# A change to a kernel

A Trainium2 kernel in raw Bass. Each change is traced through the code before it is run; then its result is given, and at the end why.

## The inputs

From the reference program:

~~~python
kernel_name = 'mk_conv_seq_d1_conv_nchw192_cba063'
_drawn_inputs = setup_inputs
def setup_inputs(seed: int = 0):
    np.random.seed(seed)
    _w = jnp.asarray
    def _rec_inputs():
        import jax
        import jax.numpy as jnp
        _gk = jax.random.key(seed)
        x = 7.572e-06 + 1 * jax.random.normal(jax.random.fold_in(_gk, 1), (16, 192, 56, 56), jnp.float32)
        return x
    x = _rec_inputs()
    def _L0_conv_setup():
        import jax, jax.numpy as jnp
        import numpy as np
        DIM = 192
        WIN = 7
        HEADS = 6
        SHIFT = 3
        HID = 4 * DIM
        def _ln(x, w, b, eps=1e-05):
            m = jnp.mean(x, axis=-1, keepdims=True)
            v = jnp.var(x, axis=-1, keepdims=True)
            return (x - m) * jax.lax.rsqrt(v + eps) * w + b
        key = jax.random.key(seed)
        ks = jax.random.split(key, 8)
        B, C, H, W = (16, DIM, 56, 56)
        s = lambda k, shape, fan: jax.random.normal(k, shape, jnp.float32) * (1.0 / np.sqrt(fan))
        return {'x': jax.random.normal(ks[0], (B, C, H, W), jnp.float32), 'norm1_w': jnp.ones((C,), jnp.float32), 'norm1_b': jnp.zeros((C,), jnp.float32), 'qkv_w': s(ks[1], (3 * C, C), C), 'qkv_b': jnp.zeros((3 * C,), jnp.float32), 'proj_w': s(ks[2], (C, C), C), 'proj_b': jnp.zeros((C,), jnp.float32), 'norm2_w': jnp.ones((C,), jnp.float32), 'norm2_b': jnp.zeros((C,), jnp.float32), 'fc1_w': s(ks[3], (HID, C), C), 'fc1_b': jnp.zeros((HID,), jnp.float32), 'fc2_w': s(ks[4], (C, HID), HID), 'fc2_b': jnp.zeros((C,), jnp.float32)}
    _L0_conv_all = _L0_conv_setup()
    _L0_conv_in = {k: v for k, v in _L0_conv_all.items() if k in ('norm1_w', 'norm1_b', 'qkv_w', 'qkv_b', 'proj_w', 'proj_b', 'norm2_w', 'norm2_b', 'fc1_w', 'fc1_b', 'fc2_w', 'fc2_b', )}
    del _L0_conv_all
    return {
        "x": x,
        "L0_conv_norm1_w": _L0_conv_in["norm1_w"],
        "L0_conv_norm1_b": _L0_conv_in["norm1_b"],
        "L0_conv_qkv_w": _L0_conv_in["qkv_w"],
        "L0_conv_qkv_b": _L0_conv_in["qkv_b"],
        "L0_conv_proj_w": _L0_conv_in["proj_w"],
        "L0_conv_proj_b": _L0_conv_in["proj_b"],
        "L0_conv_norm2_w": _L0_conv_in["norm2_w"],
        "L0_conv_norm2_b": _L0_conv_in["norm2_b"],
        "L0_conv_fc1_w": _L0_conv_in["fc1_w"],
        "L0_conv_fc1_b": _L0_conv_in["fc1_b"],
        "L0_conv_fc2_w": _L0_conv_in["fc2_w"],
        "L0_conv_fc2_b": _L0_conv_in["fc2_b"],
    }
def setup_inputs(seed=0):
    import zlib
    import numpy as np
    out = dict(_drawn_inputs(seed))
    spreads = {'L0_conv_norm1_w': (1.0, 0.2),
     'L0_conv_norm1_b': (0.0, 0.1),
     'L0_conv_qkv_b': (0.0, 0.1),
     'L0_conv_proj_b': (0.0, 0.1),
     'L0_conv_norm2_w': (1.0, 0.2),
     'L0_conv_norm2_b': (0.0, 0.1),
     'L0_conv_fc1_b': (0.0, 0.1),
     'L0_conv_fc2_b': (0.0, 0.1)}
    factors = {}
    for name, (base, spread) in spreads.items():
        noise = np.random.default_rng([zlib.crc32(name.encode()), seed]).standard_normal(out[name].shape)
        drawn = base * np.exp(spread * noise) if base else spread * noise
        out[name] = jnp.asarray(drawn.astype(out[name].dtype))
    for name, factor in factors.items():
        out[name] = (out[name] * factor).astype(out[name].dtype)
    return out
~~~

## The kernel

This version passes the check below. Parts that the changes do not touch are left out, as marked.

~~~python
import numpy as np
import concourse.bass as bass
from concourse import mybir
from contextlib import ExitStack
F32 = mybir.dt.float32
F32R = mybir.dt.float32r
ALU = mybir.AluOpType
ACT = mybir.ActivationFunctionType
AX = mybir.AxisListType
B, C, H, W = 16, 192, 56, 56
WIN, SHIFT, HEADS = 7, 3, 6
DH = C // HEADS
HID = 4 * C
N = WIN * WIN
NW = W // WIN
NE = N + N % 2
T = NW * N
UPB = H // WIN
UNITS = B * UPB
CM = 128
CR = C - CM
MT = HID // 128
HB = 3
PAIRS = NW // 2
TP = 2 * N
WP = 64
SP = WP + N
ROWS = [2, 2, 2, 1]
CHUNKS = [[W * r for r in ROWS], [TP] * PAIRS]
TM = max(CHUNKS[0])
SLOTS = UPB
AHEAD = SLOTS - 1
SCALE = float(DH) ** -0.5
EPS = 1e-5
PA = 4 * W - SHIFT
PB = T - SHIFT
SMALL = 16 * (12 + 6 + 3 + MT)
BANK_USES = [("x2", 0, 2), ("x2", 1, 3),
# ... lines 39 to 42 left out
BANK_OF = {(n, i): b for n, i, b in BANK_USES}
LAG = {"x1": 0, "vt": 1, "s": 2, "pt": 2, "o": 2, "ln2": 2, "x2": 3}
def use_before(name, part, t):
    b = BANK_OF[name, part]
    own = [(n, i) for n, i, bank in BANK_USES if bank == b]
    at = own.index((name, part))
    for back in range(1, 4 * len(own)):
        n, i = own[(at - back) % len(own)]
        v = t - (LAG[n] + (back - at + len(own) - 1) // len(own))
        if not isinstance(v, int) or 0 <= v < UNITS:
            return n, i, v
    return None
QKV_COLS = [(2 * C, CM), (2 * C + CM, CR), (0, CM), (C, CM), (CM, CR), (C + CM, CR)]
QKV_TILES = [(0, 128), (128, 64), (192, 128), (320, 128), (448, 128)]
QKV_READS = {4: 3, 3: 7, 2: 8}
QK_COPIES = 8
def nth(unit, per_unit, i):
    return unit * per_unit + (i + 1)
def swin_block_program(nc, x, n1w, n1b, qkv_wt, qkv_b, proj_wt, proj_b, n2w, n2b,
                       fc1_wt, fc1_b, fc2_wt, fc2_b, out):
    ctx = ExitStack()
    with ctx:
        def sb(name, shape, dt=F32):
            return ctx.enter_context(nc.sbuf_tensor(name, shape, dt))
        def sem(name):
            return ctx.enter_context(nc.semaphore(name))
        ident = sb("ident", [128, 128])
        half = sb("half", [128, PAIRS])
        eps = sb("eps", [128, PAIRS])
        NQ, NF = 3 * C, HID
        wq = [sb(f"wq_{p}", [128, NQ], F32R) for p in ("mh", "ml", "rh", "rl")]
        wp = [sb(f"wp_{p}", [128, C], F32R) for p in ("mh", "ml", "rh", "rl")]
        w1 = [sb(f"w1_{p}", [128, NF], F32R) for p in ("mh", "ml", "rh", "rl")]
        w2h = sb("w2h", [128, MT, C], F32R)
        w2l = sb("w2l", [128, MT, CM], F32R)
        w2r = sb("w2r", [128, MT, 128], F32R)
        bq = sb("bq", [128, 5])
        pb = sb("pb", [1, C])
        bp = sb("bp", [64, C], F32R)
        ones = sb("ones", [64, TP], F32R)
        b1 = sb("b1", [128, MT])
        b2 = sb("b2", [128, 2])
        raw_m = sb("raw_m", [128, NF])
        raw_r = sb("raw_r", [128, NF])
        raw_2 = sb("raw_2", [128, MT, C])
        scl_m = sb("scl_m", [128, NF])
        scl_r = sb("scl_r", [128, NF])
        nwb = sb("nwb", [128, 8])
        xt = sb("xt", [128, SLOTS, 2, T])
        st = [sb(f"st{i}", [TM, PAIRS, 6]) for i in range(2)]
        mv = [sb(f"mv{i}", [TM, PAIRS, 2]) for i in range(2)]
        ve = [sb(f"ve{i}", [TM, PAIRS]) for i in range(2)]
        rs = [sb(f"rs{i}", [TM, PAIRS]) for i in range(2)]
        xn = [sb(f"xn{i}", [TM, PAIRS, C]) for i in range(2)]
        x1 = [sb(f"x1_{p}", [128, NW, WP], F32R) for p in ("h", "l", "r")]
        x2 = [sb(f"x2_{p}", [128, T], F32R) for p in ("h", "l", "r")]
        qm = sb("qm", [128, T])
        km = sb("km", [128, NW, 4 * N])
        qr = sb("qr", [CR, T])
        kr = sb("kr", [CR, NW, 2 * N])
        vbd = sb("vbd", [128, NW, 3, WP])
        pr = sb("pr", [SP, PAIRS, HEADS * WP])
# ... lines 105 to 111 left out
        hl = sb("hl", [128, HB, T], F32R)
        yl = sb("yl", [CR, T])
        yr = sb("yr", [CR, T])
        att = ctx.enter_context(nc.psum_tensor("att", [128, 4, 512], F32))
        hid = [ctx.enter_context(nc.psum_tensor(f"hid{i}", [128, 512], F32)) for i in range(2)]
        yps = [ctx.enter_context(nc.psum_tensor(f"yps{i}", [128, 512], F32)) for i in range(2)]
        HI_LO = {"x1": [p[:, :, 0:N] for p in x1]}
        for name, parts in (("x2", x2), ("o", o)):
            HI_LO[name] = [p.rearrange("p (w n) -> p w n", w=NW) for p in parts]
        def bank(name, i):
            if name == "ln1":
                return yps[i][:, :]
            if name == "qkv":
                return hid[i == 3][:, :]
            return att[:, BANK_OF[name, i], :]
        s_raw = [sem(f"raw_loaded_{i}") for i in range(4)]
        s_small = sem("small_loaded")
# ... lines 129 to 137 left out
        s_pe = {n: sem(f"pe_{n}") for n in ("ln1", "x1", "qkv", "vt", "s", "pt", "o", "ln2", "x2", "fc1", "fc2")}
        s_stats = [sem(f"bn_stats_done_{i}") for i in range(2)]
        s_seen = sem("bn_stats_seen")
        s_mv = [sem(f"mean_var_done_{i}") for i in range(2)]
        s_ve = [sem(f"var_eps_done_{i}") for i in range(2)]
        s_rs = [sem(f"rstd_done_{i}") for i in range(2)]
        s_norm = [sem(f"normalised_{i}") for i in range(2)]
        s_hi = {n: sem(f"hi_{n}") for n in ("x1", "x2", "o")}
        s_lo = {n: sem(f"lo_{n}") for n in ("x1", "x2", "o")}
# ... lines 147 to 165 left out
        def runs(i):
            a = i * T + SHIFT * W + SHIFT
            b = a + PA
            body = [(a, PB, 0)] if i < UPB - 1 else [(a, PA, 0), (b % (H * W), PB - PA, PA)]
            return body + [(a - SHIFT, SHIFT, PB)]
        def transfers(i):
            return 16 * 2 * len(runs(i))
        def rows_by_window(ap, j):
            r0, n = sum(ROWS[:j]), ROWS[j]
            return ap.rearrange("p (w r c) -> p r w c", r=WIN, w=NW)[:, r0:r0 + n]
        def windows_by_row(ap, j):
            return ap.rearrange("p (r w c) -> p w r c", r=WIN, w=NW)[:, 2 * j:2 * j + 2]
        def last_read(name, i, v):
            if name in ("x1", "x2", "o"):
                return s_lo[name], v, 2, i
            if name == "ln2":
                return s_norm[1], v, PAIRS, 2 * i + 1
            return {"vt": (s_vbd, v, 2, i), "s": (s_sub, v, PAIRS, i), "pt": (s_ptc, v, PAIRS, i)}[name]
        def probs(j):
            return pr[:, j, :].rearrange("p (h m) -> p h m", h=HEADS)[:, :, 0:N]
        def by_window(ps):
            return ps.rearrange("p (w n) -> p w n", w=NW)
        def even(ps):
            return ps[:, 0:NW * NE].rearrange("p (w n) -> p w n", w=NW)
        def five(ps, w, c0, m, act):
            wmh, wml, wrh, wrl = w
            xh, xl, xrr = act
            nc.tensor.matmul(ps, wmh[:, c0:c0 + m], xh, start=True, stop=False)
            nc.tensor.matmul(ps, wml[:, c0:c0 + m], xh, start=False, stop=False)
            nc.tensor.matmul(ps, wmh[:, c0:c0 + m], xl, start=False, stop=False)
            nc.tensor.matmul(ps, wrh[:, c0:c0 + m], xrr, start=False, stop=False)
            return nc.tensor.matmul(ps, wrl[:, c0:c0 + m], xrr, start=False, stop=True)
        def five_tokens(ps, w, act, stop):
            wmh, wml, wrh, wrl = w
            xh, xl, xrr = act
            nc.tensor.matmul(ps, xh, wmh[:, 0:C], start=True, stop=False)
            nc.tensor.matmul(ps, xh, wml[:, 0:C], start=False, stop=False)
            nc.tensor.matmul(ps, xl, wmh[:, 0:C], start=False, stop=False)
            nc.tensor.matmul(ps, xrr, wrh[:, 0:C], start=False, stop=False)
            return nc.tensor.matmul(ps, xrr, wrl[:, 0:C], start=False, stop=stop)
        block = ctx.enter_context(nc.Block())
        @block.sync
        def _(sp):
            def load(b, i):
                if not (isinstance(b, int) and b == 0):
                    sp.wait_ge(s_st[i], b * transfers(i))
                for px, n, at in runs(i):
                    sp.dma_start(xt[:, i, 0, at:at + n], xf[b, 0:CM, px:px + n]).then_inc(s_x[i], 16)
                    sp.dma_start(xt[0:CR, i, 1, at:at + n], xf[b, CM:C, px:px + n]).then_inc(s_x[i], 16)
            def store(b, i):
                sp.wait_ge(s_ym, b * UPB + (i + 1))
                sp.wait_ge(s_or, b * UPB + (i + 1))
                for px, n, at in runs(i):
                    sp.dma_start(of[b, 0:CM, px:px + n], xt[:, i, 0, at:at + n]).then_inc(s_st[i], 16)
                    sp.dma_start(of[b, CM:C, px:px + n], xt[0:CR, i, 1, at:at + n]).then_inc(s_st[i], 16)
            for k, (vec, cols) in enumerate(((n1w, 0), (n1b, 2), (n2w, 4), (n2b, 6))):
                sp.dma_start(nwb[:, cols:cols + 1], vec[0:CM].rearrange("(p a) -> p a", a=1)).then_inc(s_small, 16)
                for h in range(2):
                    sp.dma_start(nwb[h * CR:(h + 1) * CR, cols + 1:cols + 2],
                                 vec[CM:C].rearrange("(p a) -> p a", a=1)).then_inc(s_small, 16)
            at = 0
            for c0, m in QKV_COLS:
                t, r = next((k, at - s) for k, (s, n) in enumerate(QKV_TILES) if s <= at < s + n)
                sp.dma_start(bq[r:r + m, t:t + 1], qkv_b[c0:c0 + m].rearrange("(p a) -> p a", a=1)).then_inc(s_small, 16)
                at += m
            sp.dma_start(b2[:, 0:1], fc2_b[0:CM].rearrange("(p a) -> p a", a=1)).then_inc(s_small, 16)
            sp.dma_start(b2[0:CR, 1:2], fc2_b[CM:C].rearrange("(p a) -> p a", a=1)).then_inc(s_small, 16)
            sp.dma_start(pb[:, :], proj_b.rearrange("(a c) -> a c", a=1)).then_inc(s_small, 16)
            for m in range(MT):
                sp.dma_start(b1[:, m:m + 1], fc1_b[m * 128:(m + 1) * 128].rearrange("(p a) -> p a", a=1)).then_inc(s_small, 16)
            at = 0
            for c0, m in QKV_COLS:
                sp.dma_start(raw_m[:, at:at + m], qkv_wt[0:CM, c0:c0 + m]).then_inc(s_raw[0], 16)
                for h in range(2):
                    sp.dma_start(raw_r[h * CR:(h + 1) * CR, at:at + m], qkv_wt[CM:C, c0:c0 + m]).then_inc(s_raw[0], 16)
                at += m
            sp.dma_start(raw_2[:, :, :], fc2_wt.rearrange("(m p) n -> p m n", p=128)).then_inc(s_raw[3], 16)
            for n, (wt, cols) in enumerate(((proj_wt, C), (fc1_wt, NF))):
                sp.wait_ge(s_rawfree, n + 1)
                sp.dma_start(raw_m[:, 0:cols], wt[0:CM, :]).then_inc(s_raw[n + 1], 16)
                for h in range(2):
                    sp.dma_start(raw_r[h * CR:(h + 1) * CR, 0:cols], wt[CM:C, :]).then_inc(s_raw[n + 1], 16)
            def image(b, following=True):
                for i in range(UPB):
                    store(b, i)
                    if i + AHEAD < UPB:
                        load(b, i + AHEAD)
                    elif following:
                        load(b + 1, i + AHEAD - UPB)
# ... lines 255 to 262 left out
        def steps(eng, step):
            for t in range(SLOTS):
                step(t, t, 0)
            with eng.Fori(1, UNITS // SLOTS) as it:
                for k in range(SLOTS):
                    step(it * SLOTS + k, k, it)
            for t in range(UNITS, UNITS + 4):
                step(t, t % SLOTS, t // SLOTS)
        def streams(t):
            return [not isinstance(t, int) or 0 <= t - lag < UNITS for lag in range(5)] + [t - lag for lag in range(1, 5)]
        @block.tensor
        def _(pe):
            pe.wait_ge(s_id, 2)
            pe.wait_ge(s_small, SMALL)
            def claim(name, parts, t):
                waits = []
                for i in parts:
                    use = use_before(name, i, t)
                    if use is not None:
                        done, v, per, n = last_read(*use)
                        if waits and waits[-1][0] is done:
                            n = max(n, waits.pop()[3])
                        waits.append((done, v, per, n))
                for done, v, per, n in waits:
                    pe.wait_ge(done, nth(v, per, n))
            pe.wait_ge(s_raw[0], 16 * 18)
            for t, (c0, m) in enumerate(QKV_TILES):
                nc.tensor.matmul(hid[0][0:m, t:t + 1], raw_m[:, c0:c0 + m], nwb[:, 2:3], start=True, stop=False)
                last = nc.tensor.matmul(hid[0][0:m, t:t + 1], raw_r[0:CR, c0:c0 + m], nwb[0:CR, 3:4], start=False, stop=True)
            last.then_inc(s_bias_mm, 1)
            pe.wait_ge(s_raw[2], 16 * 3)
            for m in range(MT):
                nc.tensor.matmul(hid[1][:, m:m + 1], raw_m[:, m * 128:(m + 1) * 128], nwb[:, 6:7], start=True, stop=False)
                last = nc.tensor.matmul(hid[1][:, m:m + 1], raw_r[0:CR, m * 128:(m + 1) * 128], nwb[0:CR, 7:8], start=False, stop=True)
            last.then_inc(s_bias_mm, 1)
            pe.wait_ge(s_zero, 1)
            pe.wait_ge(s_split, 4)
            pe.wait_ge(s_bias, 2)
            def to_tokens(tile_m, tile_r):
                for j, n in enumerate(CHUNKS[0]):
                    c, cc = j // 2, j % 2
                    at = sum(CHUNKS[0][:j])
                    ps = bank("ln1", c)[0:n, cc * C:(cc + 1) * C]
                    nc.tensor.transpose(ps[:, 0:CM], tile_m[:, at:at + n], ident[:, :])
                    last = nc.tensor.transpose(ps[:, CM:C], tile_r[:, at:at + n], ident[0:CR, 0:CR])
                    if cc == 1:
                        last.then_inc(s_pe["ln1"], 1)
            def project(t):
                for j in range(PAIRS):
                    c, cc = j // 2, j % 2
                    if cc == 0:
                        claim("ln2", (c,), t)
                    ps = bank("ln2", c)[0:TP, cc * C:(cc + 1) * C]
                    five_tokens(ps, wp, [p[:, TP * j:TP * j + TP] for p in o], False)
                    last = nc.tensor.matmul(ps, ones[:, :], bp[:, :], start=False, stop=True)
                    if cc == 1:
                        last.then_inc(s_pe["ln2"], 1)
            def to_channels(name, ln, t, v, place):
                claim(name, (0, 1), t)
                for g, (c0, m) in enumerate(((0, CM), (CM, CR))):
                    for j, n in enumerate(CHUNKS[ln]):
                        if g == 0 and j < 3 and name == "x1":
                            pe.wait_ge(s_norm[ln], nth(v, PAIRS, j + (j == 2)))
                        last = nc.tensor.transpose(place(bank(name, g)[0:m, 0:T], j), xn[ln][0:n, j, c0:c0 + m], ident[0:n, 0:n])
                    last.then_inc(s_pe[name], 1)
            def fc1(t, v, m):
                if m == 0:
                    pe.wait_ge(s_lo["x2"], nth(v, 2, 1))
                    if not isinstance(t, int) or t - 1 < UNITS:
                        pe.wait_ge(s_qkv, nth(t - 1, QK_COPIES, QK_COPIES - 1))
                if m >= 2 or (isinstance(t, int) and t - 1 >= UNITS):
                    pe.wait_ge(s_gelu, v * MT + (m - 1))
                five(hid[m % 2][:, 0:T], w1, m * 128, 128, [p[:, :] for p in x2]).then_inc(s_pe["fc1"], 1)
            def fc2(t, v, m):
                pe.wait_ge(s_hh, nth(v, MT, m))
                if m == 0 and (not isinstance(t, int) or t < UNITS):
                    pe.wait_ge(s_norm[0], nth(t, PAIRS, PAIRS - 1))
                elif m == 0:
                    pe.wait_ge(s_yr, v)
                a, z = m == 0, m == MT - 1
                b = m % HB
                ym, yx = yps[0][:, 0:T], yps[1][:, 0:T]
                nc.tensor.matmul(ym, w2h[:, m, 0:CM], hh[:, b, :], start=a, stop=False)
                nc.tensor.matmul(ym, w2l[:, m, :], hh[:, b, :], start=False, stop=False)
                nc.tensor.matmul(yx, w2r[:, m, :], hh[:, b, :], start=a, stop=z, skip_group_check=True)
                if m < MT - 1:
                    pe.wait_ge(s_hl, nth(v, MT - 1, m))
                else:
                    pe.wait_ge(s_hl_last, nth(v, 1, 0))
                nc.tensor.matmul(ym, w2h[:, m, 0:CM], hl[:, b, :], start=False, stop=z)
                nc.tensor.matmul(yx[0:CR], w2h[:, m, CM:C], hl[:, b, :], start=False, stop=z,
                                 skip_group_check=True).then_inc(s_pe["fc2"], 1)
            def scores(t, v, j):
                claim("s", (j,), t)
                for wi in range(2):
                    w = 2 * j + wi
                    rows = bank("s", j)[WP * wi:WP * wi + N, :]
                    nc.tensor.matmul(rows[:, 0:4 * N], qm[:, N * w:N * w + N], km[:, w, :], start=True, stop=True)
                    last = nc.tensor.matmul(rows[:, 4 * N:6 * N], qr[:, N * w:N * w + N], kr[:, w, :], start=True, stop=True)
                last.then_inc(s_pe["s"], 1)
            def probs_t(t, v, j):
                claim("pt", (j,), t)
                pe.wait_ge(s_prob, nth(v, PAIRS, j))
                for p in range(3):
                    last = nc.tensor.transpose(bank("pt", j)[0:SP, 128 * p:128 * p + SP],
                                               pr[:, j, 2 * WP * p:2 * WP * p + SP], ident[0:SP, 0:SP])
                last.then_inc(s_pe["pt"], 1)
            def weighted(t, v, j):
                if j == 0:
                    pe.wait_ge(s_vbd, nth(v, 2, 1))
                    claim("o", (0, 1), t)
                pe.wait_ge(s_ptc, nth(v, PAIRS, j))
                for wi in range(2):
                    w = 2 * j + wi
                    for p in range(3):
                        ps = bank("o", p // 2)[WP * (p % 2):WP * (p % 2) + WP, N * w:N * w + N]
                        last = nc.tensor.matmul(ps, vbd[0:SP, w, p, :], pt[:, j % 2, p, WP * wi:WP * wi + N],
                                                start=True, stop=True)
                if j == PAIRS - 1:
                    last.then_inc(s_pe["o"], 1)
            def qkv(t, tile):
                c0, m = QKV_TILES[tile]
                if tile == 4 and (not isinstance(t, int) or t >= 4):
                    pe.wait_ge(s_gelu, nth(t - 4, MT, MT - 1))
                elif tile == 2:
                    pe.wait_ge(s_qkv, nth(t - 1, QK_COPIES, QKV_READS[4] - 1))
                five(even(bank("qkv", tile)[0:m]), wq, c0, m, [p[:, :, 0:NE] for p in x1]).then_inc(s_pe["qkv"], 1)
            def values(t):
                for j in range(PAIRS):
                    c, cc = j // 2, j % 2
                    if cc == 0:
                        claim("vt", (c,), t)
                    pairs = [p[:, 2 * j:2 * j + 2, :].rearrange("p w n -> p (w n)") for p in x1]
                    last = five_tokens(bank("vt", c)[:, cc * C:(cc + 1) * C], wq, pairs, True)
                    if cc == 1:
                        last.then_inc(s_pe["vt"], 1)
            def step(t, k, it):
                W_, X, Y, Z, E, x, y, z, e = streams(t)
                if E:
                    fc2(t, e, 3)
                if Z:
                    to_channels("x2", 1, t, z, windows_by_row)
                if Y:
                    pe.wait_ge(s_qkv, nth(y, QK_COPIES, QK_COPIES - 1))
                    scores(t, y, 0)
                    scores(t, y, 1)
                if E:
                    fc2(t, e, 4)
                if Y:
                    scores(t, y, 2)
                    scores(t, y, 3)
                if X:
                    pe.wait_ge(s_lo["x1"], nth(x, 2, 1))
                    qkv(t, 4)
                    qkv(t, 3)
                if E:
                    fc2(t, e, 5)
                if Y:
                    probs_t(t, y, 0)
                    probs_t(t, y, 1)
                if X:
                    qkv(t, 2)
                if Y:
                    weighted(t, y, 0)
                    probs_t(t, y, 2)
                    weighted(t, y, 1)
                    probs_t(t, y, 3)
                if W_:
                    pe.wait_ge(s_x[k], (it + 1) * transfers(k))
                    if E:
                        pe.wait_ge(s_yr, nth(e, 1, 0))
                    to_tokens(xt[:, k, 0, :], xt[0:CR, k, 1, :])
                if Y:
                    weighted(t, y, 2)
                    weighted(t, y, 3)
                if X:
                    values(t)
                if Z:
                    fc1(t, z, 0)
                    fc1(t, z, 1)
                if Y:
                    pe.wait_ge(s_lo["o"], nth(y, 2, 1))
                    project(t)
                if Z:
                    fc2(t, z, 0)
                    fc1(t, z, 2)
                    fc2(t, z, 1)
                    fc1(t, z, 3)
                if W_:
                    to_channels("x1", 0, t, t, rows_by_window)
                if Z:
                    fc2(t, z, 2)
                    fc1(t, z, 4)
                    fc1(t, z, 5)
            steps(pe, step)
        @block.scalar
        def _(act):
            act.wait_ge(s_zero, 1)
            act.wait_ge(s_bias, 2)
            def copy(dst, src, done):
                nc.scalar.activation(dst, src, ACT.Copy).then_inc(done, 1)
            def biased(dst, src, bias, done):
                return nc.scalar.activation(dst, src, ACT.Identity, bias=bias).then_inc(done, 1)
            def hi_parts(name, v, signals):
                for i, (dst, m) in enumerate(((0, CM), (2, CR))):
                    if i < signals:
                        act.wait_ge(s_pe[name], nth(v, signals, i))
                    src = by_window(bank(name, i)[0:m, 0:T])
                    if name == "o":
                        biased(HI_LO[name][dst][0:m], src, bq[0:m, i:i + 1], s_hi[name])
                    else:
                        copy(HI_LO[name][dst][0:m], src, s_hi[name])
            def gelu(v, m):
                act.wait_ge(s_pe["fc1"], nth(v, MT, m))
                for dst, done in ((hh, s_hh), (hf, s_gelu)):
                    nc.scalar.activation(dst[:, m % HB, :], hid[m % 2][:, 0:T], ACT.Gelu, bias=b1[:, m:m + 1]).then_inc(done, 1)
            def y_low(v):
                act.wait_ge(s_pe["fc2"], nth(v, MT, MT - 1))
                copy(yl[:, :], yps[1][CR:128, 0:T], s_ylo)
            def exps(v, j):
                act.wait_ge(s_sub, nth(v, PAIRS, j))
                nc.scalar.activation(probs(j), probs(j), ACT.Exp, scale=SCALE).then_inc(s_exp, 1)
            def pt_copy(v, j):
                act.wait_ge(s_pe["pt"], nth(v, PAIRS, j))
                src = bank("pt", j)[0:SP, 0:384].rearrange("p (a m) -> p a m", a=3)[:, :, 0:SP]
                copy(pt[:, j % 2, :, 0:SP], src, s_ptc)
# ... lines 489 to 494 left out
            def qkv_out(v, i, tile):
                act.wait_ge(s_pe["qkv"], nth(v, 3, i))
                for dst, r, m in places[tile]:
                    biased(dst, even(bank("qkv", tile)[r:r + m])[:, :, 0:N], bq[r:r + m, tile:tile + 1], s_qkv)
            def step(t, k, it):
                W_, X, Y, Z, E, x, y, z, e = streams(t)
                if Z:
                    hi_parts("x2", z, 2)
                if Y:
                    exps(y, 0)
                    exps(y, 1)
                if Y:
                    exps(y, 2)
                if X:
                    qkv_out(x, 0, 4)
                if Y:
                    exps(y, 3)
                    pt_copy(y, 0)
                    pt_copy(y, 1)
                if E:
                    y_low(e)
                if X:
                    qkv_out(x, 1, 3)
                if Y:
                    pt_copy(y, 2)
                    pt_copy(y, 3)
                if X:
                    qkv_out(x, 2, 2)
                if Y:
                    hi_parts("o", y, 1)
                if Z:
                    gelu(z, 0)
                    gelu(z, 1)
                if Z:
                    gelu(z, 2)
                    gelu(z, 3)
                if W_:
                    hi_parts("x1", t, 2)
                if Z:
                    gelu(z, 4)
                    gelu(z, 5)
            steps(act, step)
        @block.vector
        def _(dve):
            for t in (*x1, bp):
                nc.vector.memset(t[:].bitcast(F32), 0.0)
            for t in (km, kr, vbd, pr, pt, mv[0], mv[1]):
                nc.vector.memset(t[:], 0.0)
            nc.vector.memset(ones[:, :].bitcast(F32), 1.0)
            nc.vector.memset(att[:, :, :], 0.0).then_inc(s_zero, 1)
            scaled = 1
            dve.wait_ge(s_small, SMALL)
            dve.wait_ge(s_zero, 1)
            nc.vector.tensor_copy(bp[0:1, :], pb[:, :]).then_inc(s_scaled, 1)
            dve.wait_ge(s_scaled, scaled)
            nc.vector.tensor_tensor(bp[32:33, :], pb[:, :], bp[0:1, :].bitcast(F32), ALU.subtract)
            for n, (w, cols, nw) in enumerate(((wq, NQ, 0), (wp, C, None), (w1, NF, 4))):
                dve.wait_ge(s_raw[n], 16 * (18 if n == 0 else 3))
                sm_, sr_ = raw_m, raw_r
                if nw is not None:
                    if n:
                        dve.wait_ge(s_split, n)
                    nc.vector.tensor_scalar(scl_m[:, 0:cols], raw_m[:, 0:cols], nwb[:, nw:nw + 1], None, ALU.mult).then_inc(s_scaled, 1)
                    nc.vector.tensor_scalar(scl_r[:, 0:cols], raw_r[:, 0:cols], nwb[:, nw + 1:nw + 2], None, ALU.mult).then_inc(s_scaled, 1)
                    scaled += 2
                    dve.wait_ge(s_scaled, scaled)
# ... lines 561 to 565 left out
                nc.vector.tensor_tensor(w[1][:, :], sm_[:, 0:cols], w[0][:, :].bitcast(F32), ALU.subtract)
                nc.vector.tensor_tensor(w[3][:, :], sr_[:, 0:cols], w[2][:, :].bitcast(F32), ALU.subtract).then_inc(s_split, 1)
                if n < 2:
                    if n == 0:
# ... lines 570 to 573 left out
            nc.vector.tensor_copy(w2h[:, :, :], raw_2[:, :, :]).then_inc(s_scaled, 1)
            nc.vector.tensor_copy(w2r[:, :, 0:CR], raw_2[:, :, CM:C]).then_inc(s_scaled, 1)
            dve.wait_ge(s_scaled, scaled + 2)
            nc.vector.tensor_tensor(w2l[:, :, :], raw_2[:, :, 0:CM], w2h[:, :, 0:CM].bitcast(F32), ALU.subtract)
            nc.vector.tensor_tensor(w2r[:, :, CR:128], raw_2[:, :, CM:C], w2r[:, :, 0:CR].bitcast(F32), ALU.subtract).then_inc(s_split, 1)
            dve.wait_ge(s_bias_mm, 1)
            for t, (c0, m) in enumerate(QKV_TILES):
                last = nc.vector.tensor_tensor(bq[0:m, t:t + 1], bq[0:m, t:t + 1], hid[0][0:m, t:t + 1], ALU.add)
            last.then_inc(s_bias, 1)
            dve.wait_ge(s_bias_mm, 2)
            nc.vector.tensor_tensor(b1[:, :], b1[:, :], hid[1][:, 0:MT], ALU.add).then_inc(s_bias, 1)
            def norm_stats(ln, name, s):
                for j, n in enumerate(CHUNKS[ln]):
                    c, cc = j // 2, j % 2
                    if cc == 0:
                        dve.wait_ge(s_pe[name], nth(s, 2, c))
                    nc.vector.bn_stats(st[ln][0:n, j, :], bank(name, c)[0:n, cc * C:(cc + 1) * C]).then_inc(s_stats[ln], 1)
                dve.wait_ge(s_stats[ln], nth(s, PAIRS, PAIRS - 1))
                dve.sem_inc(s_seen, 1)
                for j, n in enumerate(CHUNKS[ln]):
                    nc.vector.bn_aggr(mv[ln][0:n, j, :], st[ln][0:n, j, :]).then_inc(s_mv[ln], 1)
            def normalise(ln, name, s, first, end):
                dve.wait_ge(s_rs[ln], nth(s, 1, 0))
                for j in range(first, end):
                    n = CHUNKS[ln][j]
                    c, cc = j // 2, j % 2
                    nc.vector.tensor_scalar(xn[ln][0:n, j, :], bank(name, c)[0:n, cc * C:(cc + 1) * C], mv[ln][0:n, j, 0:1],
                                            rs[ln][0:n, j:j + 1], ALU.subtract, ALU.mult).then_inc(s_norm[ln], 1)
            def lo_parts(name, v):
                xh, xl, xrr = HI_LO[name]
                dve.wait_ge(s_hi[name], nth(v, 2, 0))
                for i, (lo, m, hi) in enumerate(((xl, CM, xh), (xrr[CR:128], CR, xrr[0:CR]))):
                    if i:
                        dve.wait_ge(s_hi[name], nth(v, 2, 1))
                    src = by_window(bank(name, i)[0:m, 0:T])
                    if name == "o":
                        nc.vector.scalar_tensor_tensor(out=lo, in0=src, scalar=bq[0:m, i:i + 1], in1=hi.bitcast(F32),
                                                       op0=ALU.add, op1=ALU.subtract).then_inc(s_lo[name], 1)
                    else:
                        nc.vector.tensor_tensor(lo, src, hi.bitcast(F32), ALU.subtract).then_inc(s_lo[name], 1)
            def hidden_lo(v, m):
                dve.wait_ge(s_gelu, nth(v, MT, m))
                b = m % HB
                nc.vector.tensor_tensor(hl[:, b, :], hf[:, b, :], hh[:, b, :].bitcast(F32), ALU.subtract).then_inc(s_hl, 1)
            def finish(v, k):
                dve.wait_ge(s_pe["fc2"], nth(v, MT, MT - 1))
                nc.vector.scalar_tensor_tensor(out=xt[:, k, 0, :], in0=yps[0][:, 0:T], scalar=b2[:, 0:1],
                                               in1=xt[:, k, 0, :], op0=ALU.add, op1=ALU.add).then_inc(s_ym, 1)
                dve.wait_ge(s_ylo, nth(v, 1, 0))
                if not (isinstance(v, int) and v == 0):
                    dve.wait_ge(s_or, v)
                nc.vector.scalar_tensor_tensor(out=yr[:, :], in0=yps[1][0:CR, 0:T], scalar=b2[0:CR, 1:2],
                                               in1=yl[:, :], op0=ALU.add, op1=ALU.add).then_inc(s_yr, 1)
            def shift(v, j):
                dve.wait_ge(s_pe["s"], nth(v, PAIRS, j))
                sc = bank("s", j)[0:SP, 0:HEADS * N].rearrange("p (h m) -> p h m", m=N)
                nc.vector.reduce_max(mx[:, j, :], sc, AX.X).then_inc(s_mx, 1)
                dve.wait_ge(s_mx, nth(v, PAIRS, j))
                most = mx[:, j, :].unsqueeze(2).to_broadcast([SP, HEADS, N])
                nc.vector.tensor_tensor(probs(j), sc, most, ALU.subtract).then_inc(s_sub, 1)
            def sums(v, j):
                dve.wait_ge(s_exp, nth(v, PAIRS, j))
                nc.vector.reduce_sum(sm[:, j, :], probs(j), AX.X).then_inc(s_sum, 1)
                dve.wait_ge(s_sum, nth(v, PAIRS, j))
                nc.vector.reciprocal(rc[:, j, :], sm[:, j, :]).then_inc(s_rec, 1)
            def v_blocks(s, c):
                dve.wait_ge(s_pe["vt"], nth(s, 2, c))
                src = bank("vt", c)[:, 0:2 * C].rearrange("p (j a d) -> p j a d", j=2, a=3)
                dst = vbd[:, 4 * c:4 * c + 4, :, :].rearrange("p (j w) a d -> p w j a d", w=2)
                for wi in range(2):
                    for e in range(2):
                        last = nc.vector.tensor_copy(dst[WP * e:WP * e + WP, wi, :, :, DH * e:DH * e + DH],
                                                     src[WP * wi:WP * wi + WP, :, :, DH * e:DH * e + DH])
                last.then_inc(s_vbd, 1)
            def step(t, k, it):
                W_, X, Y, Z, E, x, y, z, e = streams(t)
                if Z:
                    lo_parts("x2", z)
                if Y:
                    shift(y, 0)
                    shift(y, 1)
                    sums(y, 0)
                    shift(y, 2)
                    sums(y, 1)
                    shift(y, 3)
                    sums(y, 2)
                    sums(y, 3)
                if E:
                    finish(e, (k - 4) % SLOTS)
                if W_:
                    norm_stats(0, "ln1", t)
                if X:
                    v_blocks(x, 0)
                if Y:
                    lo_parts("o", y)
                if W_:
                    normalise(0, "ln1", t, 0, PAIRS)
                if X:
                    v_blocks(x, 1)
                if Z:
                    hidden_lo(z, 0)
                    hidden_lo(z, 1)
                if Y:
                    norm_stats(1, "ln2", y)
                if Z:
                    hidden_lo(z, 2)
                if Y:
                    normalise(1, "ln2", y, 0, 2)
                if Z:
                    hidden_lo(z, 3)
                if Y:
                    normalise(1, "ln2", y, 2, PAIRS)
                if W_:
                    lo_parts("x1", t)
                if Z:
                    hidden_lo(z, 4)
            steps(dve, step)
        @block.gpsimd
        def _(pool):
            nc.gpsimd.memset(ident[:, :], 0.0).then_inc(s_id, 1)
            nc.gpsimd.memset(half[:, :], -0.5).then_inc(s_ve[0], 1)
            nc.gpsimd.memset(eps[:, :], EPS).then_inc(s_ve[0], 1)
            pool.wait_ge(s_id, 1)
            nc.gpsimd.affine_select(out=ident[:, :], in_=ident[:, :], compare_op=ALU.not_equal, fill=1.0,
                                    base=0, pattern=[[-1, 128]], channel_multiplier=1).then_inc(s_id, 1)
            pool.wait_ge(s_ve[0], 2)
            def rstd(ln, s):
                pool.wait_ge(s_mv[ln], nth(s, PAIRS, PAIRS - 1))
                n = max(CHUNKS[ln])
                nc.gpsimd.tensor_tensor(ve[ln][0:n, :], mv[ln][0:n, :, 1], eps[0:n, :], ALU.add).then_inc(s_ve[ln], 1)
                pool.wait_ge(s_ve[ln], nth(s, 1, 0) + (2 if ln == 0 else 0))
                nc.gpsimd.tensor_tensor(rs[ln][0:n, :], ve[ln][0:n, :], half[0:n, 0:PAIRS], ALU.pow).then_inc(s_rs[ln], 1)
            def hidden_lo_last(v):
                pool.wait_ge(s_gelu, nth(v, MT, MT - 1))
                b = (MT - 1) % HB
                nc.gpsimd.tensor_tensor(hl[:, b, :], hf[:, b, :], hh[:, b, :].bitcast(F32), ALU.subtract).then_inc(s_hl_last, 1)
            def residual(v, k):
                pool.wait_ge(s_yr, nth(v, 1, 0))
                nc.gpsimd.tensor_tensor(xt[0:CR, k, 1, :], yr[:, :], xt[0:CR, k, 1, :], ALU.add).then_inc(s_or, 1)
            def step(t, k, it):
                W_, X, Y, Z, E, x, y, z, e = streams(t)
                if E:
                    hidden_lo_last(e)
                if Y:
                    for j in range(PAIRS):
                        pool.wait_ge(s_rec, nth(y, PAIRS, j))
                        each = rc[:, j, :].unsqueeze(2).to_broadcast([SP, HEADS, N])
                        nc.gpsimd.tensor_tensor(probs(j), probs(j), each, ALU.mult).then_inc(s_prob, 1)
                if E:
                    residual(e, (k - 4) % SLOTS)
                if W_:
                    rstd(0, t)
                if Y:
                    rstd(1, y)
            steps(pool, step)
def kernel(x, L0_conv_norm1_w, L0_conv_norm1_b, L0_conv_qkv_w, L0_conv_qkv_b, L0_conv_proj_w, L0_conv_proj_b,
# ... lines 730 to 742 left out
    for name, a in given.items():
        a = np.ascontiguousarray(a)
        arrays[f"in_{name}"] = a
        args.append(nc.dram_tensor(f"in_{name}", a.shape, mybir.dt.from_np(a.dtype), kind="ExternalInput").ap())
    args.append(nc.dram_tensor("out", (B, C, H, W), F32, kind="ExternalOutput").ap())
# ... lines 748 to 750 left out
~~~

## The check

Each version is built for the chip and then run in the instruction-level simulator with its race detector on. The run must end, and the outputs must be finite and agree with the reference within bounds. A version can fail by a data race, a semaphore race, a deadlock, NaN or inf, wrong values, a read of memory that it has not written, or a refusal by the build. The simulator fills memory that was never written with NaN and refuses most reads of bytes that still belong to an earlier tile. The race detector takes semaphore waits and drains, with what follows from them, as order. Queue order serves between TensorE's matmuls and transposes, except in the row-tile case below; on another engine it does not order a compute instruction's write after an earlier compute instruction's read, whatever the distance. It also counts as data races, when nothing orders them, two engines on one PSUM bank and 32-partition quadrant, reads included; two matmuls from different row tiles of one tiling mode into one bank and quadrant; and two Pool instructions in which different Q7 cores both read or both write the same 16 partitions, the cores being counted from each operand's start partition. A wait on an engine's compute instruction covers its earlier compute instructions. Most reads of SBUF or PSUM bytes last written under another tensor's name are refused, padding included.

## Change 1, to the kernel above

~~~diff
--- before.py
+++ after.py
@@ -25,9 +25,7 @@
 TP = 2 * N
 WP = 64
 SP = WP + N
-ROWS = [2, 2, 2, 1]
-CHUNKS = [[W * r for r in ROWS], [TP] * PAIRS]
-TM = max(CHUNKS[0])
+LN_PITCH = {"ln1": 256, "ln2": C}
 SLOTS = UPB
 AHEAD = SLOTS - 1
 SCALE = float(DH) ** -0.5
@@ -78,8 +76,8 @@
         w2r = sb("w2r", [128, MT, 128], F32R)
         bq = sb("bq", [128, 5])
         pb = sb("pb", [1, C])
-        bp = sb("bp", [64, C], F32R)
-        ones = sb("ones", [64, TP], F32R)
+        bp = sb("bp", [128, C], F32R)
+        ones = sb("ones", [128, TP], F32R)
         b1 = sb("b1", [128, MT])
         b2 = sb("b2", [128, 2])
         raw_m = sb("raw_m", [128, NF])
@@ -89,11 +87,11 @@
         scl_r = sb("scl_r", [128, NF])
         nwb = sb("nwb", [128, 8])
         xt = sb("xt", [128, SLOTS, 2, T])
-        st = [sb(f"st{i}", [TM, PAIRS, 6]) for i in range(2)]
-        mv = [sb(f"mv{i}", [TM, PAIRS, 2]) for i in range(2)]
-        ve = [sb(f"ve{i}", [TM, PAIRS]) for i in range(2)]
-        rs = [sb(f"rs{i}", [TM, PAIRS]) for i in range(2)]
-        xn = [sb(f"xn{i}", [TM, PAIRS, C]) for i in range(2)]
+        st = [sb(f"st{i}", [TP, PAIRS, 6]) for i in range(2)]
+        mv = [sb(f"mv{i}", [TP, PAIRS, 2]) for i in range(2)]
+        ve = [sb(f"ve{i}", [TP, PAIRS]) for i in range(2)]
+        rs = [sb(f"rs{i}", [TP, PAIRS]) for i in range(2)]
+        xn = [sb(f"xn{i}", [TP, PAIRS, C]) for i in range(2)]
         x1 = [sb(f"x1_{p}", [128, NW, WP], F32R) for p in ("h", "l", "r")]
         x2 = [sb(f"x2_{p}", [128, T], F32R) for p in ("h", "l", "r")]
         qm = sb("qm", [128, T])
@@ -170,9 +168,11 @@
             return body + [(a - SHIFT, SHIFT, PB)]
         def transfers(i):
             return 16 * 2 * len(runs(i))
-        def rows_by_window(ap, j):
-            r0, n = sum(ROWS[:j]), ROWS[j]
-            return ap.rearrange("p (w r c) -> p r w c", r=WIN, w=NW)[:, r0:r0 + n]
+        def by_pair(ap, j):
+            return ap[:, TP * j:TP * j + TP]
+        def ln_chunk(name, j):
+            at = j % 2 * LN_PITCH[name]
+            return bank(name, j // 2)[0:TP, at:at + C]
         def windows_by_row(ap, j):
             return ap.rearrange("p (r w c) -> p w r c", r=WIN, w=NW)[:, 2 * j:2 * j + 2]
         def last_read(name, i, v):
@@ -298,21 +298,20 @@
             pe.wait_ge(s_zero, 1)
             pe.wait_ge(s_split, 4)
             pe.wait_ge(s_bias, 2)
-            def to_tokens(tile_m, tile_r):
-                for j, n in enumerate(CHUNKS[0]):
-                    c, cc = j // 2, j % 2
-                    at = sum(CHUNKS[0][:j])
-                    ps = bank("ln1", c)[0:n, cc * C:(cc + 1) * C]
-                    nc.tensor.transpose(ps[:, 0:CM], tile_m[:, at:at + n], ident[:, :])
-                    last = nc.tensor.transpose(ps[:, CM:C], tile_r[:, at:at + n], ident[0:CR, 0:CR])
-                    if cc == 1:
+            def to_tokens(k):
+                for j in range(PAIRS):
+                    c, at = j // 2, j % 2 * LN_PITCH["ln1"]
+                    for g in range(2):
+                        ps = bank("ln1", c)[0:TP, at + CM * g:at + CM * g + 128]
+                        last = nc.tensor.transpose(ps, windows_by_row(xt[:, k, g, :], j), ident[:, :])
+                    if j % 2 == 1:
                         last.then_inc(s_pe["ln1"], 1)
             def project(t):
                 for j in range(PAIRS):
                     c, cc = j // 2, j % 2
                     if cc == 0:
                         claim("ln2", (c,), t)
-                    ps = bank("ln2", c)[0:TP, cc * C:(cc + 1) * C]
+                    ps = ln_chunk("ln2", j)
                     five_tokens(ps, wp, [p[:, TP * j:TP * j + TP] for p in o], False)
                     last = nc.tensor.matmul(ps, ones[:, :], bp[:, :], start=False, stop=True)
                     if cc == 1:
@@ -320,10 +319,10 @@
             def to_channels(name, ln, t, v, place):
                 claim(name, (0, 1), t)
                 for g, (c0, m) in enumerate(((0, CM), (CM, CR))):
-                    for j, n in enumerate(CHUNKS[ln]):
-                        if g == 0 and j < 3 and name == "x1":
-                            pe.wait_ge(s_norm[ln], nth(v, PAIRS, j + (j == 2)))
-                        last = nc.tensor.transpose(place(bank(name, g)[0:m, 0:T], j), xn[ln][0:n, j, c0:c0 + m], ident[0:n, 0:n])
+                    for j in range(PAIRS):
+                        if g == 0 and name == "x1":
+                            pe.wait_ge(s_norm[ln], nth(v, PAIRS, j))
+                        last = nc.tensor.transpose(place(bank(name, g)[0:m, 0:T], j), xn[ln][:, j, c0:c0 + m], ident[0:TP, 0:TP])
                     last.then_inc(s_pe[name], 1)
             def fc1(t, v, m):
                 if m == 0:
@@ -392,8 +391,8 @@
                     c, cc = j // 2, j % 2
                     if cc == 0:
                         claim("vt", (c,), t)
-                    pairs = [p[:, 2 * j:2 * j + 2, :].rearrange("p w n -> p (w n)") for p in x1]
-                    last = five_tokens(bank("vt", c)[:, cc * C:(cc + 1) * C], wq, pairs, True)
+                    pairs = [p[:, 2 * j:2 * j + 2, :].rearrange("p w n -> p (w n)")[:, 0:WP + N] for p in x1]
+                    last = five_tokens(bank("vt", c)[0:WP + N, cc * C:(cc + 1) * C], wq, pairs, True)
                     if cc == 1:
                         last.then_inc(s_pe["vt"], 1)
             def step(t, k, it):
@@ -431,7 +430,7 @@
                     pe.wait_ge(s_x[k], (it + 1) * transfers(k))
                     if E:
                         pe.wait_ge(s_yr, nth(e, 1, 0))
-                    to_tokens(xt[:, k, 0, :], xt[0:CR, k, 1, :])
+                    to_tokens(k)
                 if Y:
                     weighted(t, y, 2)
                     weighted(t, y, 3)
@@ -449,7 +448,7 @@
                     fc2(t, z, 1)
                     fc1(t, z, 3)
                 if W_:
-                    to_channels("x1", 0, t, t, rows_by_window)
+                    to_channels("x1", 0, t, t, by_pair)
                 if Z:
                     fc2(t, z, 2)
                     fc1(t, z, 4)
@@ -541,6 +540,7 @@
             for t in (km, kr, vbd, pr, pt, mv[0], mv[1]):
                 nc.vector.memset(t[:], 0.0)
             nc.vector.memset(ones[:, :].bitcast(F32), 1.0)
+            nc.vector.memset(xt[CR:128, :, 1, :], 0.0)
             nc.vector.memset(att[:, :, :], 0.0).then_inc(s_zero, 1)
             scaled = 1
             dve.wait_ge(s_small, SMALL)
@@ -583,22 +583,19 @@
             dve.wait_ge(s_bias_mm, 2)
             nc.vector.tensor_tensor(b1[:, :], b1[:, :], hid[1][:, 0:MT], ALU.add).then_inc(s_bias, 1)
             def norm_stats(ln, name, s):
-                for j, n in enumerate(CHUNKS[ln]):
-                    c, cc = j // 2, j % 2
-                    if cc == 0:
-                        dve.wait_ge(s_pe[name], nth(s, 2, c))
-                    nc.vector.bn_stats(st[ln][0:n, j, :], bank(name, c)[0:n, cc * C:(cc + 1) * C]).then_inc(s_stats[ln], 1)
+                for j in range(PAIRS):
+                    if j % 2 == 0:
+                        dve.wait_ge(s_pe[name], nth(s, 2, j // 2))
+                    nc.vector.bn_stats(st[ln][:, j, :], ln_chunk(name, j)).then_inc(s_stats[ln], 1)
                 dve.wait_ge(s_stats[ln], nth(s, PAIRS, PAIRS - 1))
                 dve.sem_inc(s_seen, 1)
-                for j, n in enumerate(CHUNKS[ln]):
-                    nc.vector.bn_aggr(mv[ln][0:n, j, :], st[ln][0:n, j, :]).then_inc(s_mv[ln], 1)
+                for j in range(PAIRS):
+                    nc.vector.bn_aggr(mv[ln][:, j, :], st[ln][:, j, :]).then_inc(s_mv[ln], 1)
             def normalise(ln, name, s, first, end):
                 dve.wait_ge(s_rs[ln], nth(s, 1, 0))
                 for j in range(first, end):
-                    n = CHUNKS[ln][j]
-                    c, cc = j // 2, j % 2
-                    nc.vector.tensor_scalar(xn[ln][0:n, j, :], bank(name, c)[0:n, cc * C:(cc + 1) * C], mv[ln][0:n, j, 0:1],
-                                            rs[ln][0:n, j:j + 1], ALU.subtract, ALU.mult).then_inc(s_norm[ln], 1)
+                    nc.vector.tensor_scalar(xn[ln][:, j, :], ln_chunk(name, j), mv[ln][:, j, 0:1],
+                                            rs[ln][:, j:j + 1], ALU.subtract, ALU.mult).then_inc(s_norm[ln], 1)
             def lo_parts(name, v):
                 xh, xl, xrr = HI_LO[name]
                 dve.wait_ge(s_hi[name], nth(v, 2, 0))
@@ -642,8 +639,8 @@
                 dst = vbd[:, 4 * c:4 * c + 4, :, :].rearrange("p (j w) a d -> p w j a d", w=2)
                 for wi in range(2):
                     for e in range(2):
-                        last = nc.vector.tensor_copy(dst[WP * e:WP * e + WP, wi, :, :, DH * e:DH * e + DH],
-                                                     src[WP * wi:WP * wi + WP, :, :, DH * e:DH * e + DH])
+                        last = nc.vector.tensor_copy(dst[WP * e:WP * e + N, wi, :, :, DH * e:DH * e + DH],
+                                                     src[WP * wi:WP * wi + N, :, :, DH * e:DH * e + DH])
                 last.then_inc(s_vbd, 1)
             def step(t, k, it):
                 W_, X, Y, Z, E, x, y, z, e = streams(t)
@@ -699,10 +696,9 @@
             pool.wait_ge(s_ve[0], 2)
             def rstd(ln, s):
                 pool.wait_ge(s_mv[ln], nth(s, PAIRS, PAIRS - 1))
-                n = max(CHUNKS[ln])
-                nc.gpsimd.tensor_tensor(ve[ln][0:n, :], mv[ln][0:n, :, 1], eps[0:n, :], ALU.add).then_inc(s_ve[ln], 1)
+                nc.gpsimd.tensor_tensor(ve[ln][:, :], mv[ln][:, :, 1], eps[0:TP, :], ALU.add).then_inc(s_ve[ln], 1)
                 pool.wait_ge(s_ve[ln], nth(s, 1, 0) + (2 if ln == 0 else 0))
-                nc.gpsimd.tensor_tensor(rs[ln][0:n, :], ve[ln][0:n, :], half[0:n, 0:PAIRS], ALU.pow).then_inc(s_rs[ln], 1)
+                nc.gpsimd.tensor_tensor(rs[ln][:, :], ve[ln][:, :], half[0:TP, 0:PAIRS], ALU.pow).then_inc(s_rs[ln], 1)
             def hidden_lo_last(v):
                 pool.wait_ge(s_gelu, nth(v, MT, MT - 1))
                 b = (MT - 1) % HB
~~~

### Trace

1. The diff, hunk by hunk.
 - Constants: `ROWS`, `CHUNKS` and `TM` go; `LN_PITCH` arrives (256 for ln1, 192 for ln2).
 - `bp` and `ones` grow from 64 to 128 partitions.
 - `st`, `mv`, `ve`, `rs`, `xn` shrink from 112 to 98 partitions.
 - `rows_by_window` is replaced by `by_pair` and `ln_chunk`.
 - `to_tokens(k)` transposes window pairs from both halves of `xt`, 128 partitions each, into `yps`; `project` uses `ln_chunk`.
 - `to_channels` uses 98 rows for every j and waits on `s_norm[0]` for each j of x1.
 - `values` uses 113 stationary columns and 113 PSUM partitions of vt.
 - DVE gains a memset of `xt[CR:128, :, 1, :]`.
 - `norm_stats`, `normalise` and `rstd` lose the ragged chunk sizes.
 - `v_blocks` copies 49 rows in place of 64.

2. Token order. `windows_by_row(xt[:, k, g, :], j)` views 392 positions as (r w c) and takes windows 2j and 2j+1, giving [128, 2, 7, 7], which is 98 columns in order w, r, c. j=0 takes windows 0 and 1; j=3 takes 6 and 7. The transposed chunk therefore has partition = 49·(w mod 2) + 7r + c. `by_pair` puts it back at columns 98j to 98j+97, so bank x1 is laid out as 8 windows of 49. `hi_parts` reads it with `by_window`, "p (w n)". The removed pair took row chunks of 112 and 56 and scattered them to "p (w r c)", the same final layout. The x2 path still scatters with `windows_by_row`, 98 per j, so raster order returns before the MLP and the store. Token order agrees throughout.

3. PSUM extent of to_tokens. For j=1, `at` is 256. g=0 writes columns 256 to 383 and g=1 writes 384 to 511, so the 512-column bank is filled exactly. For j=0 they are 0 to 127 and 128 to 255. `ln_chunk("ln1", j)` reads `at:at + 192`: 128 main channels, then 64 of the rest. Columns `at`+192 to `at`+255 hold transposed zeros and are not read. Every read element, 98 partitions by 192 columns, was written.

4. Does g=1 read unwritten bytes? The loads write `xt[0:CR, i, 1, ...]` only, so partitions 64 to 127 come from `nc.vector.memset(xt[CR:128, :, 1, :], 0.0)`, which covers all eight slots. It precedes the `att` memset that carries `.then_inc(s_zero, 1)`, and PE has `pe.wait_ge(s_zero, 1)` before its steps. A wait on that instruction covers the earlier one. The DMA loads of `xt[:, i, 0, :]` and `xt[0:CR, i, 1, :]` run unordered with the memset, but share no byte with it: one differs in the half, the other in partitions. `finish` writes half 0 and `residual` writes partitions 0 to 63, so the zeros survive. The memset is a plain SBUF write starting at partition 64.

5. Is the new transpose operand legal? Data is [128, 2, 7, 7] with strides 7, 56, 1; identity is [128, 128]; output is [98, 128] fp32 in one bank. There are three free dimensions, and partitions come from dim 0 alone, as the Trainium skill's SBUF page demands. Passing transposes already had three free dims, but on the output. The skill's operand layout allows 4-D patterns; whether the builder insists on a flat data operand is not shown. This remains a small doubt.

6. `yps` reuse. At step t, PE waits for `s_yr` of e before `to_tokens`. `finish` does the yps[0] read first, then waits `s_ylo`, then reads yps[1] and signals `s_yr`; all three reads of the fc2 result are thus covered. DVE reads yps[0] after the first ln1 signal while PE writes yps[1], a different bank. The signal remains at odd j, two per unit, which matches `nth(s, 2, j // 2)`. `fc2(z, 0)` waits for `s_norm[0]` at PAIRS-1 before overwriting. Its `start=a` matmuls cover 128 partitions in each bank, so bits set by transposes are cleared on all quadrants.

7. Norm semaphores. `norm_stats` gives four increments each of `s_stats` and `s_mv`; PAIRS is 4, as before. x1 waits now run nth(v, 4, 0..3), that is 4v+1 to 4v+4, against four `normalise` increments. No wait exceeds its supply. PE reaches `to_channels("x1")` after `fc2(z, 0)`, whose wait already asks for 4t+4, so no new cycle is made. On the first trip, t=0, no fc2 runs, and DVE normalises after Pool's `rstd` alone.

8. WAR on `st`, `mv`, `xn[0]`. `bn_aggr` reads `st`, then s_mv → Pool → s_rs → DVE orders the next unit's `bn_stats`. `normalise` reads `mv`; its four increments are awaited by PE in `to_channels`, and PE's next ln1 signal precedes the next `bn_aggr`. `xn[0]` is read by PE before that same next signal. All are ordered.

9. Ragged partitions. All of `mv`, 98 by 4 by 2, is written by four `bn_aggr`, so Pool's full read finds no stale lanes. `eps[0:TP]` and `half[0:TP]` start at partition 0 like the outputs, so each Q7 core keeps its own 16 partitions. The existing wait on `s_ve` still separates the two Pool operations.

10. Bias matmul. `bp` is zeroed over 128 partitions, rows 0 and 32 then get the high and low parts, and `ones` is 1.0 on 128 partitions. The sum is bias high plus low, unchanged. K is now 128, matching the `five_tokens` matmuls into the same bank, so no different row tile appears. `s_split` at 4 follows both bp writes on DVE.

11. values and v_blocks. `[:, 0:WP + N]` takes 113 columns: window 2j at 0 to 48, zero padding at 49 to 63, window 2j+1 at 64 to 112. PSUM rows 0 to 112 are written; `v_blocks` reads rows 0 to 48 and 64 to 112. In `vbd`, rows 49 to 63 are no longer copied, and they keep the memset zero; `weighted` reads `vbd[0:SP]`, 0 to 112, so it sees zeros there. Those rows were zero before as well, since x1 padding is zero. The memset and the first copies are ordered by DVE's wait on `s_zero`.

12. Could 113, an odd stationary width in F32R, be refused? NE pads 49 to 50 for the moving operand and its output, so an evenness rule on streamed elements is suggested. Here the moving side is `wq[:, 0:C]`, 192 wide, and the output free size is 192; 113 is the partition count. The Trainium skill reports float32r among matmuls whose written partitions follow M, and states no parity for M. No printed line settles it, so a doubt is kept.

13. Leftover names: none of the printed lines after the edit use `ROWS`, `CHUNKS`, `TM` or `rows_by_window`. Lines 105 to 111 and others are left out, so uses there cannot be checked. Per-partition SBUF bytes do not grow.

14. Weighing. No order, count or value fault was found. The riskiest new access is the PE read of `xt[64:128, k, 1, :]`, closed by the memset followed by `s_zero`. What remains is a build refusal over the multi-dim transpose operand or the 113-wide F32R stationary. The forecast is a pass.

Verdict before the run: it passes the check (chance of passing: 83 in 100).

### Result

The version was refused by the build.

~~~text
AssertionError: matmul: the stationary operand (lhsT) lowers to [[6272, 128], [7, 2], [56, 7], [1, 7]], which must be a [K, M] pattern with exactly one free dimension (got 4 dims including the partition dim); slice or rearrange lhsT so its free dims merge (the compiler back end: "RHS AP can only have one free dimension")
  line 456, in _: steps(pe, step)
  line 265, in steps: step(t, t, 0)
  line 433, in step: to_tokens(k)
  line 306, in to_tokens: last = nc.tensor.transpose(ps, windows_by_row(xt[:, k, g, :], j), ident[:, :])
~~~

## Trying a fix

Step 5 found this and kept it only as a doubt: `windows_by_row` gives `lhsT` the free dims [7, 2], [56, 7], [1, 7], where the build allows one. A repair needs flat 98-column chunks in `to_tokens`, with the window order restored by the copies from the x1 banks, since 98 raster tokens fill no rectangle of rows and windows.

~~~diff
--- before.py
+++ after.py
@@ -114,5 +114,5 @@
         hid = [ctx.enter_context(nc.psum_tensor(f"hid{i}", [128, 512], F32)) for i in range(2)]
         yps = [ctx.enter_context(nc.psum_tensor(f"yps{i}", [128, 512], F32)) for i in range(2)]
-        HI_LO = {"x1": [p[:, :, 0:N] for p in x1]}
+        HI_LO = {"x1": [p[:, :, 0:N].rearrange("p w (r c) -> p w r c", r=WIN) for p in x1]}
         for name, parts in (("x2", x2), ("o", o)):
             HI_LO[name] = [p.rearrange("p (w n) -> p w n", w=NW) for p in parts]
@@ -186,4 +186,9 @@
         def by_window(ps):
             return ps.rearrange("p (w n) -> p w n", w=NW)
+        def channels(name, i, m):
+            ps = bank(name, i)[0:m, 0:T]
+            if name == "x1":
+                return ps.rearrange("p (r w c) -> p w r c", r=WIN, w=NW)
+            return by_window(ps)
         def even(ps):
             return ps[:, 0:NW * NE].rearrange("p (w n) -> p w n", w=NW)
@@ -304,5 +309,5 @@
                     for g in range(2):
                         ps = bank("ln1", c)[0:TP, at + CM * g:at + CM * g + 128]
-                        last = nc.tensor.transpose(ps, windows_by_row(xt[:, k, g, :], j), ident[:, :])
+                        last = nc.tensor.transpose(ps, by_pair(xt[:, k, g, :], j), ident[:, :])
                     if j % 2 == 1:
                         last.then_inc(s_pe["ln1"], 1)
@@ -467,5 +472,5 @@
                     if i < signals:
                         act.wait_ge(s_pe[name], nth(v, signals, i))
-                    src = by_window(bank(name, i)[0:m, 0:T])
+                    src = channels(name, i, m)
                     if name == "o":
                         biased(HI_LO[name][dst][0:m], src, bq[0:m, i:i + 1], s_hi[name])
@@ -603,5 +608,5 @@
                     if i:
                         dve.wait_ge(s_hi[name], nth(v, 2, 1))
-                    src = by_window(bank(name, i)[0:m, 0:T])
+                    src = channels(name, i, m)
                     if name == "o":
                         nc.vector.scalar_tensor_tensor(out=lo, in0=src, scalar=bq[0:m, i:i + 1], in1=hi.bitcast(F32),
~~~

Each `lhsT` is now 98 adjacent columns. `by_pair` returns raster order to the x1 banks, and both copies read it as windows, rows, columns into 49-token slots, so values agree and no semaphore count moves. The copies gain a third free dimension, as `v_blocks` already has. The odd width of 113 in `values`, hidden until now, remains the larger doubt. A pass is likelier than not. Chance of passing: 74 in 100.

The patched version passed the check.

The pass confirms that flat data cures the refusal and that the copies' window view keeps the values. It also clears the 113-wide stationary in `values`. No order is added and the 98-token chunks stay; only the pairing by window leaves the transpose. "needs flat 98-column chunks" is too strict: flatness is the rule, and the old 112 and 56 were flat too. The hunks were tested together, and not on a chip.

## Why change 1 failed

The build's rule is that a transpose's data is the matmul's stationary operand, whose free dims have to merge into one. Between dims of count above 1, as all three are here, a dim merges with the next inner one only if its stride is that dim's stride times its count: 7 is not 56·7, and 56 is not 1·7. The passing kernel transposed contiguous slices, `tile_m[:, at:at + n]`, and used `windows_by_row` and `rows_by_window` only to place the output.

On a chip. The build refuses this version, so no program exists and nothing reaches a chip.

The trace in hindsight. Step 5 went wrong. It wrote out the right pattern and noted that the passing three-dim patterns stood on the output, then answered with "The skill's operand layout allows 4-D patterns" and left the rest as "a small doubt". That layout describes operands in general, not the stationary one; the step never asked which matmul operand the transposed data becomes.

The printed code pointed there: the printed transposes of the passing kernel took flat data (`tile_m[:, at:at + n]`, `xn[ln][0:n, j, c0:c0 + m]`, `pr[...]`), and `values` flattens x1 with `.rearrange("p w n -> p (w n)")` before using it as stationary, while `qkv` hands `five` an unflattened `p[:, :, 0:NE]` as the moving operand.

Step 14 did name the multi-dim transpose operand as a possible refusal, but ranked it below a pass. Step 12's doubt is settled: the patched version keeps the 113-wide stationary in `values` and passes. Step 2's order argument was right about values but said nothing of legality.

To carry over. When a change gives a matmul a new access pattern for its stationary operand, or a transpose one for its data, reduce that operand's strides by hand: a transpose's data is the stationary operand, and outside `perf_mode=DoubleRow` the build asks that the stationary operand's free dims merge into one.
